# A change to a kernel

A Trainium2 kernel in raw Bass. Each change is traced through the code before it is run; then its result is given, and at the end why.

## The inputs

From the reference program:

~~~python
kernel_name = 'mk_macaron_d2_jaxref_r4_62ea2a'
~~~

The reference program's inputs, by name, type and shape:

~~~text
L0_attn_x: float32 [2, 2048, 256]
L0_attn_Wq: float32 [256, 256]
L0_attn_Wk: float32 [256, 256]
L0_attn_Wv: float32 [256, 256]
L0_attn_Wo: float32 [256, 256]
L0_ffn_gate_w: float32 [2, 256]
L0_ffn_w1: float32 [2, 256, 1024]
L0_ffn_b1: float32 [2, 1024]
L0_ffn_w2: float32 [2, 1024, 256]
L0_ffn_b2: float32 [2, 256]
L0_ffn_sw1: float32 [256, 1024]
L0_ffn_sb1: float32 [1024]
L0_ffn_sw2: float32 [1024, 256]
L0_ffn_sb2: float32 [256]
L1_attn_W_qkv: float32 [256, 256]
L1_attn_W_o: float32 [256, 256]
L1_ffn_w_gate: float32 [704, 256]
L1_ffn_w_up: float32 [704, 256]
L1_ffn_w_down: float32 [256, 704]
~~~

## The kernel

This version passes the check below. Parts that the changes do not touch are left out, as marked.

~~~python
import itertools
from contextlib import ExitStack
import concourse.bass as bass
from concourse import mybir
F32 = mybir.dt.float32
F32R = mybir.dt.float32r
BF16 = mybir.dt.bfloat16
I32 = mybir.dt.int32
U32 = mybir.dt.uint32
ALU = mybir.AluOpType
ACT = mybir.ActivationFunctionType
AX = mybir.AxisListType
P = 128
LN_EPS = 1e-5
CLIP = 1e-6
QB = 16
FP4_MAX = 6.0
SCALE_FLOOR = 1e-12
INV_MAX = 1.0 / FP4_MAX
BELOW = 1.0 - 2.0 ** -24
EXPONENT = 0x7F800000
MAGIC = 1.5 * 2.0 ** 22
STEP = 2.0 ** 22 - 4.0
class Event:
    def __init__(self, sem, by):
        self.sem, self.by, self.base = sem, by, 0
        self.up = (sem, by)
    def __call__(self, n):
        return self.sem, self.base + n * self.by
    def close(self, n):
        self.base += n * self.by
class Chain:
    def __init__(self, sem):
        self.sem, self.n = sem, 0
    def up(self):
        self.n += 1
        return self.sem, 1
    def now(self):
        return self.sem, self.n
def build_program(nc, A):
    x_in = A["L0_attn_x"]
    nb, L, D = x_in.shape
    T = nb * L // P
    TB = L // P
    KD = D // P
    NE = A["L0_ffn_w1"].shape[0] + 1
    H0 = A["L0_ffn_w1"].shape[2]
    C0 = H0 // P
    H1 = A["L1_ffn_w_gate"].shape[0]
    C1 = (H1 + P - 1) // P
    R1 = H1 - (C1 - 1) * P
    NH = 16
    DH = D // NH
    GT = 4
    G = T // GT
    GW = GT * P
# ... lines 57 to 60 left out
    with ExitStack() as ctx:
# ... lines 62 to 66 left out
        def sb(name, shape, dt=F32, scope=ctx):
            return scope.enter_context(nc.sbuf_tensor(name, shape, dt))
# ... lines 69 to 72 left out
        psum = ctx.enter_context(nc.psum_tensor("psum", [P, 8, 512], F32))
# ... lines 74 to 80 left out
        wgT = sb("wgT", [P, KD, H1])
        wuT = sb("wuT", [P, KD, H1])
# ... lines 83 to 85 left out
        dv = Chain(ctx.enter_context(nc.semaphore("vector_own")))
# ... lines 87 to 92 left out
        def tile_stats(e, t, ok=stats_ok):
            e.bn_stats(stats[:, t, :], x[:, t, :]).then_inc(*dv.up())
            e.wait_ge(*dv.now())
            e.bn_aggr(mv[:, t, :], stats[:, t, :]).then_inc(*ok.up)
        def normalise(e, t, out):
            return e.tensor_scalar(out, x[:, t, :], mv[:, t, 0:1], rstd[:, t:t + 1], ALU.subtract, ALU.mult)
        def std_of(e, t0, n):
            return e.activation(std[:, t0:t0 + n], mv[:, t0:t0 + n, 1], ACT.Sqrt, bias=eps[:, 0:1])
        def rstd_of(e, t0, n):
            e.reciprocal(rstd[:, t0:t0 + n], std[:, t0:t0 + n]).then_inc(*dv.up())
            e.wait_ge(*dv.now())
        def blocks(ap):
            return ap.rearrange("p (k j) -> p k j", j=QB)
        class Quantise:
            def __init__(self, src, n, np_, tmp, out, summed, done):
                self.src, self.n, self.np_, self.out, self.summed, self.done = src, n, np_, out, summed, done
                self.nbk = n // QB
                self.amax, self.s, self.rs = (tmp[0][:np_, i, :self.nbk] for i in range(3))
                self.y, self.c, self.r = (tmp[1][:np_, i, :n] for i in range(3))
            def spread(self, ap):
                return ap.unsqueeze(2).to_broadcast([self.np_, self.nbk, QB])
            def vector(self, e, step):
                if step > 0:
                    e.wait_ge(*self.at)
                if step == 0:
                    made = e.tensor_reduce(self.amax, blocks(self.src), AX.X, ALU.max, apply_absolute_value=True)
                if step == 1:
                    made = e.tensor_scalar(self.s, self.amax, INV_MAX, SCALE_FLOOR, ALU.mult, ALU.max)
                if step == 2:
                    made = e.reciprocal(self.rs, self.s)
                if step == 3:
                    made = e.scalar_tensor_tensor(out=blocks(self.y), in0=blocks(self.src), scalar=BELOW,
                                                  in1=self.spread(self.rs), op0=ALU.mult, op1=ALU.mult)
                if step == 4:
                    made = e.tensor_scalar(self.c.bitcast(I32), self.y.bitcast(I32), EXPONENT, None,
                                           ALU.bitwise_and)
                if step == 5:
                    made = e.tensor_scalar(self.c, self.c, 1.0, MAGIC, ALU.max, ALU.mult)
                if step == 6:
                    e.tensor_tensor(self.r, self.y, self.c, ALU.add).then_inc(*self.summed.up)
                    return
                made.then_inc(*dv.up())
                self.at = dv.now()
            def gpsimd(self, e):
                e.tensor_tensor(self.r, self.r, self.c, ALU.subtract).then_inc(*pl.up())
                e.wait_ge(*pl.now())
                e.tensor_tensor(blocks(self.out), blocks(self.r), self.spread(self.s),
                                ALU.mult).then_inc(*self.done.up)
# ... lines 141 to 146 stand in the diff
                    super().vector(e, step)
                if step == 3:
                    e.wait_ge(*self.at)
                    e.scalar_tensor_tensor(out=blocks(self.y), in0=blocks(self.src), scalar=BELOW,
                                           in1=self.spread(self.rs), op0=ALU.mult, op1=ALU.mult).then_inc(*self.scaled.up)
                if step == 4:
                    e.wait_ge(*self.magnitude(self.number + 1))
                    e.tensor_scalar(self.c, self.c, 1.5, STEP, ALU.max, ALU.mult).then_inc(*dv.up())
                    self.at = dv.now()
                if step == 5:
                    e.wait_ge(*self.at)
                    e.tensor_tensor(self.r, self.y, self.c, ALU.add).then_inc(*self.summed.up)
            def scalar(self, e):
                e.wait_ge(*self.scaled(self.number + 1))
                e.activation(self.c, self.y, ACT.Abs).then_inc(*self.magnitude.up)
        def constants():
            with nc.Block() as block:
                @block.vector
                def _(e):
                    e.memset(eps[:], LN_EPS).then_inc(*eps_ok.up)
                @block.gpsimd
                def _(e):
                    e.memset(wdT[R1:P, C1 - 1, :], 0.0).then_inc(*pl.up())
                    e.wait_ge(*pl.now())
                    e.memset(ident[:], 0.0).then_inc(*pl.up())
                    e.wait_ge(*pl.now())
                    e.affine_select(out=ident[:], in_=ident[:], compare_op=ALU.not_equal, fill=1.0, base=0,
                                    pattern=[[-1, P]], channel_multiplier=1).then_inc(*ident_ok.up)
                @block.sync
                def _(e):
                    e.dma_start(x[:, 0:GT, :], xin[:, 0:GT, :]).then_inc(*x_in_ok[0].up)
                @block.tensor
                def _(e):
                    e.wait_ge(*ident_ok(1))
                @block.scalar
                def _(e):
                    e.wait_ge(*eps_ok(1))
        def ffn0(tag):
            with ExitStack() as scope:
# ... lines 186 to 200 left out
                AB = [(1 + k // 4 % 2, 4 + k % 4 if k < 8 else k % 4) for k in range(16)]
# ... lines 202 to 212 left out
                XT = ring_of_pairs(scope, f"xT{tag}", [P, KD, GW], 2)
                HB = ring(scope, f"hid{tag}", [P, GW], 2)
# ... lines 215 to 253 left out
                prod, hid_ok, low_ok, down_ok, done = (event(f"f0_{n}") for n in ("prod", "hid", "low", "down", "done"))
# ... lines 255 to 307 left out
                with nc.Block() as block:
                    @block.sync
                    def _(e):
# ... lines 311 to 316 left out
                        for item in range(2, 29):
# ... lines 318 to 321 left out
                            if item < 10:
                                src = piece_src(0, item - 2)
                            elif item < 26:
                                src = piece_src(*AB[item - 10])
                            else:
                                src = (A["L0_ffn_sb2"].rearrange("(a d) -> a d", a=1), A["L0_ffn_b2"][0:1, :],
# ... lines 328 to 330 left out
                            else:
                                dst = out[:] if len(src.shape) == 2 else out[:].rearrange("p (c d) -> p c d", d=D)
                            e.dma_start(dst, src).then_inc(*raw_in[slot(item)].up)
# ... lines 334 to 342 left out
                        def rows_out(r):
                            e.wait_ge(*done(2 * (SF + r + 1)))
# ... lines 345 to 354 left out
                    def _(e):
                        def transposes(p, i):
                            n, slot = 2 * p + i, p % 2
                            psv = psum[:, 3, :].rearrange("p (k t n) -> p k t n", k=KD, t=2)
# ... lines 359 to 373 left out
                        def up(n):
                            p, c = divmod(n, C0)
                            r = routed_of(p)
                            if n >= 3:
                                e.wait_ge(*hid_ok(n - 2))
                            if c == 0:
                                e.wait_ge(*xlo(2 * p + 2))
                            if p == 0 and c % 4 == 0:
                                e.wait_ge(*piece_ok(0, 2 * (c // 4)))
                                e.wait_ge(*piece_ok(0, 2 * (c // 4) + 1))
                            if r is not None and r < G:
                                e.wait_ge(*copied(r * C0 + c + 1))
                                w = [WR[n % 2][:, v] for v in range(2)]
                            else:
                                w = [w1[:, v, 0 if r is None else NE - 1, :, c * P:(c + 1) * P] for v in range(2)]
                            for k in range(KD):
                                for j, (u, v) in enumerate(((0, 0), (0, 1), (1, 0))):
                                    m = e.matmul(psum[:, n % 3, :], w[u][:, k, :], XT[p % 2][v][:, k, :],
                                                 start=(k == j == 0), stop=(k == KD - 1 and j == 2))
                            m.then_inc(*prod.up)
                        def down(n, chosen):
                            p, c = divmod(n, C0)
                            r = routed_of(p)
                            ops = psum[:, 4 + p % 2 * 2:6 + p % 2 * 2, :]
# ... lines 398 to 401 left out
                            if c == 0 and p >= 2:
                                e.wait_ge(*done(2 * (p - 1)))
# ... lines 404 to 411 left out
                        def ranks(k):
                            e.wait_ge(*batch_ok(k + 1))
                            e.wait_ge(*xlo(2 if k == 0 else 2 * (RANK_STEP[k] // C0 + 1) + 2))
                            for t0, n in RUNS[k]:
                                e.matmul(psum[:, 3, t0:t0 + n], before[:], first[:, t0:t0 + n], start=(t0 == RUNS[k][0][0]),
                                         stop=False, skip_group_check=True)
                                m = e.matmul(psum[:, 3, t0:t0 + n], ones[:], ahead[:, t0:t0 + n], start=False,
                                             stop=True, skip_group_check=True)
                            if k == NB - 1:
                                m = e.matmul(psum[:, 3, T:T + 2], ones[:], total[:], start=False, stop=True,
                                             skip_group_check=True)
                            m.then_inc(*ranked.up)
                        def constant_rows(q):
# ... lines 425 to 428 left out
                            for c in range(4 * q, 4 * q + 4):
                                for j, (u, v) in enumerate(((0, 0), (0, 1), (1, 0))):
                                    m = e.matmul(psum[:, 3, c // C0 * D:(c // C0 + 1) * D],
# ... lines 432 to 437 left out
                        e.transpose(psum[:, 0, 0:NE * C0], RAW[1][0:NE * C0, 0:P],
# ... lines 439 to 464 left out
                    def _(e):
                        def evacuate(p, i):
# ... lines 467 to 470 left out
                            e.activation(XT[p % 2][0][:, :, 2 * i * P:2 * (i + 1) * P],
                                         psum[:, 3, :].rearrange("p (k n) -> p k n", k=KD),
# ... lines 473 to 476 left out
                        def hidden(n):
                            p, c = divmod(n, C0)
                            r = routed_of(p)
                            hid, hi = HB[n % 2], HS[n % 3][0]
# ... lines 481 to 492 left out
                            e.activation(hi[:], psum[:, n % 3, :], ACT.Relu, bias=bias)
                            e.activation(hid[:], psum[:, n % 3, :], ACT.Relu, bias=bias).then_inc(*hid_ok.up)
# ... lines 495 to 497 left out
                        def stage(k):
# ... lines 499 to 505 left out
                            e.activation(YO[1][:, k % GT, :], x[:, t, :], ACT.Identity, bias=nmr[:, t:t + 1],
                                         scale=rstd[:, t:t + 1]).then_inc(*staged.up)
                        def normal(g, i):
# ... lines 509 to 514 left out
                            for j in range(2 * i, 2 * i + 2):
                                t = g * GT + j
                                e.activation(XG[p % 2][:, j, :], x[:, t, :], ACT.Identity, bias=nmr[:, t:t + 1],
                                             scale=rstd[:, t:t + 1]).then_inc(*xn_ok.up)
                        e.wait_ge(*turned(1))
                        e.activation(b1[:].rearrange("p e c -> p (e c)"), psum[:, 0, 0:NE * C0], ACT.Copy).then_inc(
# ... lines 521 to 557 left out
                    def _(e):
                        def small(made):
                            made.then_inc(*dv.up())
                            e.wait_ge(*dv.now())
# ... lines 562 to 565 left out
                        def gates(t):
                            if tag == "a":
                                e.wait_ge(*stat_in(t + 1))
                            small(e.scalar_tensor_tensor(out=junk, in0=x[:, t, :], scalar=mv[:, t, 0:1], in1=gdiff,
                                                         op0=ALU.subtract, op1=ALU.mult, accum_out=gate[:, t:t + 1]))
# ... lines 571 to 574 left out
                        def shifts(t, n):
                            e.scalar_tensor_tensor(out=nmr[:, t:t + n], in0=mv[:, t:t + n, 0], scalar=-1.0,
                                                   in1=rstd[:, t:t + n], op0=ALU.mult, op1=ALU.mult).then_inc(*nmr_ok.up)
                        def batch(k):
                            last = RUNS[k - 1][-1][0] + RUNS[k - 1][-1][1] if k else 0
                            for t0, n in RUNS[k]:
# ... lines 581 to 583 left out
                                e.tensor_scalar(second[:, run], gate[:, run], 0.0, None, ALU.is_gt).then_inc(*dv.up())
                                small(e.tensor_scalar(first[:, run], gate[:, run], 0.0, None, ALU.is_le))
                                small(e.tensor_tensor_scan(sums[:, run], first[:, run], first[:, run], left, ALU.add, ALU.max))
                                e.tensor_tensor(ahead[:, run], sums[:, run], first[:, run], ALU.subtract).then_inc(*dv.up())
                                if k == NB - 1:
                                    small(e.tensor_copy(total[:], sums[:, t0 + n - 1:t0 + n].to_broadcast([P, 2])))
                                made = e.tensor_tensor(shift[:, run], second[:, run], place_of[:, run], ALU.mult)
                            made.then_inc(*batch_ok.up)
                        def positions(k):
                            e.wait_ge(*ranked(k + 1))
                            for t0, n in RUNS[k]:
                                run = slice(t0, t0 + n)
                                small(e.tensor_tensor(pos[:, run], psum[:, 3, run], shift[:, run], ALU.add))
                                if k == NB - 1:
                                    small(e.tensor_copy(nfirst[:], psum[:, 3, T:T + 1]))
                                made = e.tensor_copy(pos_i[:, run], pos[:, run])
                            made.then_inc(*pos_ok.up)
                        def routes():
                            q, high, more = cut[:, 0:1], cut[:, 1:2], cut[:, 2:3]
                            e.tensor_scalar(expert[:], limit, nfirst[:, 0:1], None, ALU.is_ge).then_inc(*dv.up())
                            small(e.tensor_scalar(below[:], limit, nfirst[:, 0:1], None, ALU.is_le))
                            small(e.tensor_reduce(cut[:, 3:4], below[:], AX.X, ALU.add))
                            e.tensor_scalar(high, cut[:, 3:4], float(GW), None, ALU.mult).then_inc(*dv.up())
                            e.tensor_scalar(q, cut[:, 3:4], float(GW), float(-GW), ALU.mult, ALU.add).then_inc(*dv.up())
                            small(e.tensor_scalar(more, cut[:, 3:4], float(-GW), float(T * P + GW), ALU.mult, ALU.add))
                            e.tensor_scalar(mixed_i[:], row_of, q, None, ALU.add).then_inc(*dv.up())
                            small(e.tensor_scalar(back[:], pos[:], high, more, ALU.is_lt, ALU.mult))
                            small(e.tensor_tensor(back[:], back[:], second[:], ALU.mult))
                            e.tensor_tensor(back_i[:], back[:], pos[:], ALU.add).then_inc(*route_ok.up)
                        def low_x(p, i):
# ... lines 614 to 616 left out
                            e.tensor_tensor(lo[:, :, cols], psum[:, 3, :].rearrange("p (k n) -> p k n", k=KD),
                                            hi[:, :, cols].bitcast(F32), ALU.subtract).then_inc(*xlo.up)
                        def split_low(item, dst, nth):
                            hi, lo = dst
                            e.wait_ge(*split_hi(nth))
                            e.tensor_tensor(lo, raw(item)[:], hi.bitcast(F32), ALU.subtract).then_inc(*split_vec.up)
                        def low(n):
                            hi, lo = HS[n % 3]
                            e.wait_ge(*hid_ok(n + 1))
                            e.tensor_tensor(lo[:], HB[n % 2][:], hi[:].bitcast(F32),
                                            ALU.subtract).then_inc(*low_ok.up)
                        def others():
                            e.wait_ge(*rows_used(1))
                            e.wait_ge(*b2_ok(3))
                            e.tensor_tensor(other[:, 0, :], psum[:, 3, D:2 * D], other[:, 0, :], ALU.add)
                            e.tensor_tensor(other[:, 1, :], psum[:, 3, 0:D], other[:, 1, :], ALU.add).then_inc(*other_ok.up)
                        def finish(p, chosen):
# ... lines 634 to 639 left out
                            for j in range(GT // 2):
                                ps = psum[:, 4 + p % 2 * 2 + j, :]
                                if g is None:
                                    ex = 1 if r == G else chosen[r]
                                    e.tensor_tensor(YO[r % 2][:, 2 * j:2 * j + 2, :], ps.rearrange("p (t d) -> p t d", d=D),
                                                    other[:, ex, :].unsqueeze(1).to_broadcast([P, 2, D]),
                                                    ALU.add).then_inc(*done.up)
                                else:
                                    t = g * GT + 2 * j
                                    pair = x[:, t:t + 2, :].rearrange("p t d -> p (t d)")
                                    e.scalar_tensor_tensor(out=pair, in0=ps, scalar=0.5, in1=pair, op0=ALU.mult,
                                                           op1=ALU.add).then_inc(*done.up)
                                    if g == G - 1:
                                        e.wait_ge(*done(2 * p + j + 1))
                                        tile_stats(e, t)
                                        tile_stats(e, t + 1)
                        def second_bias(i):
# ... lines 657 to 661 left out
                            else:
                                e.wait_ge(*b2_ok(i))
                                e.tensor_tensor(other[:], both, other[:], ALU.add).then_inc(*b2_ok.up)
                        def add_back(k):
                            t = BACK[k]
                            e.wait_ge(*back_in[k % (2 * GT)](k // (2 * GT) + 1))
                            if t // GT < G - 1:
                                e.wait_ge(*done(2 * (t // GT if t // GT < SF else t // GT + NR) + 2))
                            e.scalar_tensor_tensor(out=x[:, t, :], in0=YO[k // GT % 2][:, k % GT, :], scalar=0.5,
                                                   in1=x[:, t, :], op0=ALU.mult, op1=ALU.add).then_inc(*added.up)
# ... lines 672 to 675 left out
                        e.tensor_tensor(gdiff, RAW[0][:, D:2 * D], RAW[0][:, 0:D], ALU.subtract).then_inc(*gdiff_ok.up)
# ... lines 677 to 694 left out
                        e.tensor_tensor(b1rs[1][:], b1r[:], b1rs[0][:].bitcast(F32), ALU.subtract).then_inc(*lo_rows.up)
# ... lines 696 to 740 left out
                    def _(e):
                        def split(p):
# ... lines 743 to 746 left out
                            e.wait_ge(*pl.now())
                            e.tensor_tensor(lo, raw(item)[:], hi.bitcast(F32),
                                            ALU.subtract).then_inc(*split_pool.up)
                        def split_low(k):
                            hi, lo = piece_dst(*AB[k])
                            e.wait_ge(*split_hi(4 + k + 1))
                            e.tensor_tensor(lo, raw(10 + k)[:], hi.bitcast(F32),
                                            ALU.subtract).then_inc(*split_pool.up)
# ... lines 755 to 787 left out
                        e.wait_ge(*pl.now())
# ... lines 789 to 856 left out
                done.close(2 * PASSES)
# ... lines 858 to 870 left out
        def attn0():
            with ExitStack() as scope:
# ... lines 873 to 878 left out
                XN, XT = ring(scope, "axn", [P, D], 2), ring_of_pairs(scope, "axT", [P, D], 2)
                MN, QK = sb("amn", [P, 2, 2 * D], scope=scope), ring(scope, "aqk", [P, 2 * D], 4)
                V, QT = ring(scope, "av", [P, NH * V1 + VW - V1], 4), ring(scope, "aqT", [P, 2 * KD, P], 3)
                QE, AT = ring(scope, "aqe", [P, KD, 2, P], 2), ring(scope, "aat", [P, NH, P], 2)
                ST, DN = ring(scope, "ast", [P, KD, HPP, VW], 2), ring(scope, "adn", [P, 2, NH], 2)
# ... lines 884 to 886 left out
                qtmp = (sb("qw_b", [P, 3, H1 // QB], scope=scope), sb("qw_y", [P, 3, H1], scope=scope))
                gu = sb("gu_raw", [P, 2, C1, D], scope=scope)
                guq = ring(scope, "gu_q", [P, D], 2)
                dn = sb("dn_raw", [P, KD, H1], scope=scope)
                dnq = sb("dn_q", [P, H1], scope=scope)
                misc, pqk, pv, pqt = (psum[:, b, :] for b in range(4))
                pat, po = (psum[:, 4, :], psum[:, 5, :]), psum[:, 6, :]
                kv = psum[:, 7, 0:KD * HPP * V1].rearrange("p (k e) -> p k e", k=KD)
# ... lines 895 to 936 left out
                def four(at, q):
                    return at.rearrange("p (k r i) n -> p k r i n", k=KD, r=NH // 4)[:, :, q]
                def stage(n, lag):
                    return 0 <= n - lag < T
                with nc.Block() as block:
                    @block.sync
                    def _(e):
# ... lines 944 to 951 left out
                        for m, name in enumerate(("L1_ffn_w_gate", "L1_ffn_w_up")):
                            e.dma_start(gu[:, m, 0:C1 - 1, :],
                                        A[name][0:full, :].rearrange("(c p) i -> p c i", p=P)).then_inc(*gu_in[m].up)
                            e.dma_start(gu[0:R1, m, C1 - 1, :], A[name][full:H1, :]).then_inc(*gu_in[m].up)
                        e.dma_start(dn[:], A["L1_ffn_w_down"].rearrange("(o p) i -> p o i", p=P)).then_inc(*dn_in.up)
                    @block.tensor
                    def _(e):
# ... lines 959 to 1004 left out
                        def x_turn(t):
                            e.wait_ge(*xn_ok(t + 1))
                            spare(("x", t))
                            for k in range(KD):
                                m = e.transpose(misc[:, k * P:(k + 1) * P], XN[t % 2][:, k * P:(k + 1) * P], ident[:])
# ... lines 1010 to 1016 left out
                        def heads_product(t):
                            qt, st, at, v = QT[t % 3], ST[t % 2], AT[t % 2], V[t % 4]
# ... lines 1019 to 1029 left out
                            for h in range(NH):
                                r0 = h % 4 * VW
                                m = e.matmul(po[r0:r0 + VW, h // 4 * P:(h // 4 + 1) * P], v[:, h * V1:h * V1 + VW],
                                             at[:, h, :], start=False, stop=(h // 4 == NH // 4 - 1),
# ... lines 1034 to 1195 left out
                    def _(e):
                        def weights(n, second):
# ... lines 1198 to 1202 left out
                            if a < 2:
# ... lines 1204 to 1206 left out
                                q = Quantise(gu[0:rows, a, c, :], D, rows, qtmp, guq[c % 2][0:rows], wq_sum, wq_ok)
                            else:
                                e.wait_ge(*dn_in(1))
                                e.wait_ge(*wq_ok(CH + c))
                                q = Quantise(dn[:, c, :], H1, P, qtmp, dnq[:], wq_sum, wq_ok)
                            for step in range(7):
                                q.vector(e, step)
                        def divide(t):
                            pov, dnm = pqt.rearrange("p (h e) -> p h e", h=NH), DN[t % 2]
                            e.wait_ge(*oturn(t + 1))
                            e.tensor_scalar(dnm[:, 0, :], pov[:, :, DH], CLIP, None, ALU.max).then_inc(*dv.up())
                            e.wait_ge(*dv.now())
                            e.reciprocal(dnm[:, 1, :], dnm[:, 0, :]).then_inc(*dv.up())
                            e.wait_ge(*dv.now())
                            if t >= 2:
                                e.wait_ge(*misc_in(misc_use["o", t - 2] + 1))
                            e.tensor_tensor(AO[t % 2][:].rearrange("p (h e) -> p h e", h=NH), pov[:, :, 0:DH],
                                            dnm[:, 1, :].unsqueeze(2).to_broadcast([P, NH, DH]),
                                            ALU.mult).then_inc(*ao_ok.up)
                        def before(t):
# ... lines 1227 to 1235 left out
                            e.tensor_tensor(st[:, :, :, 0:V1], kv.rearrange("p k (h e) -> p k h e", h=HPP),
                                            hmask[:, :, 0:V1].unsqueeze(1).to_broadcast([P, KD, HPP, V1]),
                                            ALU.mult).then_inc(*st_ok.up)
                        def mask_scores(t, half):
# ... lines 1240 to 1243 left out
                            e.tensor_tensor(four(AT[t % 2], 2 * half), pat[0].rearrange("p (k i n) -> p k i n", k=KD, i=2),
                                            causal[:].unsqueeze(1).unsqueeze(1).to_broadcast([P, KD, 2, P]),
                                            ALU.mult).then_inc(*at_vec.up)
# ... lines 1247 to 1254 left out
                        for i in range(4):
                            hi, lo = ([w[:, :, i * D:(i + 1) * D] for w in wqkv0T] if i < 3 else [w[:] for w in wo0T])
                            e.wait_ge(*w_hi(i + 1))
                            e.tensor_tensor(lo, pat[i % 2].rearrange("p (k n) -> p k n", k=KD), hi.bitcast(F32),
                                            ALU.subtract).then_inc(*w_lo.up)
# ... lines 1260 to 1264 left out
                        for n in range(T + 8):
                            if stage(n, 1):
# ... lines 1267 to 1269 left out
                                e.tensor_tensor(lo[:], misc[:, 0:D], hi[:].bitcast(F32),
                                                ALU.subtract).then_inc(*misc_free.up)
                            if stage(n, 6):
                                divide(n - 6)
                            if stage(n, 0):
                                if n >= 2:
                                    e.wait_ge(*misc_in(misc_use["x", n - 2] + 1))
                                normalise(e, n, XN[n % 2][:]).then_inc(*xn_ok.up)
                            weights(n, False)
                            if stage(n, 8):
                                t = n - 8
                                e.wait_ge(*out_ok(t + 1))
                                e.tensor_tensor(x[:, t, :], pv[:, 0:D], x[:, t, :], ALU.add).then_inc(*u_ok.up)
                                e.wait_ge(*u_ok(t + 1))
                                tile_stats(e, t)
                            if stage(n, 7):
# ... lines 1286 to 1288 left out
                                e.tensor_tensor(lo[:], misc[:, 0:D], hi[:].bitcast(F32),
                                                ALU.subtract).then_inc(*misc_free.up)
# ... lines 1291 to 1303 left out
                            if stage(n, 2):
# ... lines 1305 to 1308 left out
                                e.scalar_tensor_tensor(out=QK[t % 4][:], in0=pqk, scalar=0.0, in1=MN[:, 1, :],
                                                       op0=ALU.max, op1=ALU.add).then_inc(*qk_ok.up)
                    @block.gpsimd
                    def _(e):
                        def weights(n, second):
# ... lines 1314 to 1318 left out
                            if a < 2:
# ... lines 1320 to 1323 left out
                                Quantise(gu[0:rows, a, c, :], D, rows, qtmp, guq[c % 2][0:rows], wq_sum, wq_ok).gpsimd(e)
                            else:
# ... lines 1326 to 1328 left out
                                Quantise(dn[:, c, :], H1, P, qtmp, dnq[:], wq_sum, wq_ok).gpsimd(e)
                        def mask_odd(t, half):
                            part = four(AT[t % 2], 2 * half + 1)
                            e.wait_ge(*at_act(2 * t + half + 1))
                            e.tensor_tensor(part, part, causal[:].unsqueeze(1).unsqueeze(1).to_broadcast([P, KD, 2, P]),
                                            ALU.mult).then_inc(*at_pool.up)
                        e.memset(one[:], 1.0).then_inc(*pl.up())
                        e.wait_ge(*pl.now())
# ... lines 1337 to 1341 left out
                        e.wait_ge(*pl.now())
# ... lines 1343 to 1346 left out
                        for n in range(T + 8):
                            weights(n, False)
                            if stage(n, 3):
# ... lines 1350 to 1353 left out
                                e.tensor_tensor(QE[t % 2][:], QT[t % 3][:, 0:KD, :].unsqueeze(2).to_broadcast([P, KD, 2, P]),
                                                pmask[:].unsqueeze(1).to_broadcast([P, KD, 2, P]),
                                                ALU.mult).then_inc(*qe_ok.up)
                            if stage(n, 4):
                                mask_odd(n - 4, 0)
                            weights(n, True)
                            if stage(n, 4):
                                mask_odd(n - 4, 1)
                for ev in (xn_ok, xhi, min_ok, exp_ok, v_ok, qk_ok, qkturn, qt_ok, st_ok, kv_ok, po_ok, os_ok, oturn,
                           ao_ok, aohi, out_ok, u_ok, stats_ok):
                    ev.close(T)
                std_ok.close(1)
        def ffn1(tag, store):
            with ExitStack() as scope:
                W1 = C1 * P
                XN, XQ = ring(scope, f"fxn{tag}", [P, D], 2), ring(scope, f"fxq{tag}", [P, D], 4)
                XT, SG = ring_of_pairs(scope, f"fxT{tag}", [P, D], 2), ring(scope, f"fsg{tag}", [P, H1], 2)
                HB, HQ = ring(scope, f"fh{tag}", [P, H1], 2), ring(scope, f"fhq{tag}", [P, W1], 3)
                HT = ring_of_pairs(scope, f"fhT{tag}", [P, W1], 2)
                TMH = [(sb(f"fqb{tag}{i}", [P, 3, H1 // QB], scope=scope), sb(f"fqy{tag}{i}", [P, 3, H1], scope=scope))
                       for i in range(2)]
                TMX = [(sb(f"fxb{tag}{i}", [P, 3, D // QB], scope=scope), sb(f"fxy{tag}{i}", [P, 3, D], scope=scope))
                       for i in range(2)]
                wg, wu, wd = ([sb(f"f{n}_{p}{tag}", shape, F32R, scope) for p in ("hi", "lo")]
# ... lines 1378 to 1383 stand in the diff
                AHEAD, LAG, BEFORE_HIDDEN = 3, 3, 8
                off_ok, nid_ok, pad_ok = event("f1_off"), event("f1_nid"), event("f1_pad")
                whi_ok, wlo_ok = event("f1_whi"), event("f1_wlo")
                xn_ok, xsum, xq_ok, xturn, xhi = (event(f"f1_{n}") for n in ("xn", "xsum", "xq", "xturn", "xhi"))
                xleft, xlo = event("f1_xleft"), event("f1_xlo")
                gate_ok, sg_ok, up_ok, h_ok = (event(f"f1_{n}") for n in ("gate", "sg", "up", "h"))
                hsum, hq_ok, hturn, hhi = (event(f"f1_{n}") for n in ("hsum", "hq", "hturn", "hhi"))
                hleft, hlo = event("f1_hleft"), event("f1_hlo")
                xy, xabs, hy, habs = (event(f"f1_{n}") for n in ("xy", "xabs", "hy", "habs"))
                down_ok, u_ok, out_ok = event("f1_down"), event("f1_u"), event("x_out", 16)
# ... lines 1394 to 1402 stand in the diff
                    return [s for pair in itertools.zip_longest(xs, hs) for s in pair if s is not None]
                with nc.Block() as block:
                    @block.tensor
                    def _(e):
                        def turn_x(t):
                            e.wait_ge(*xq_ok(t + 1))
                            if t:
                                e.wait_ge(*xlo(t))
                            for k in range(KD):
                                m = e.matmul(px[:, k * P:(k + 1) * P], XQ[t % 4][:, k * P:(k + 1) * P], ident[:],
                                             start=(k == 0), stop=False, is_transpose=True, skip_group_check=True)
                            m.then_inc(*xturn.up)
                        def left_x(t):
                            e.wait_ge(*xhi(t + 1))
                            e.matmul(px[:, 0:D], nident[:], XT[t % 2][0][:], start=False, stop=True,
                                     skip_group_check=True).then_inc(*xleft.up)
                        def product(t, ps, w):
                            xh, xl = XT[t % 2]
                            for j in range(2):
                                for k in range(KD):
# ... lines 1423 to 1431 left out
                        def turn_h(t):
                            e.wait_ge(*hq_ok(t + 1))
                            if t:
                                e.wait_ge(*hlo(t))
                            for c in range(C1):
                                tr = e.matmul(phf[:, c * P:(c + 1) * P], HQ[t % 3][:, c * P:(c + 1) * P], ident[:],
# ... lines 1438 to 1491 left out
                    def _(e):
                        def normal(t):
                            if t >= 2:
                                e.wait_ge(*xsum(t - 1))
                            e.activation(XN[t % 2][:], x[:, t, :], ACT.Identity, bias=offset[:, t:t + 1],
                                         scale=rstd[:, t:t + 1]).then_inc(*xn_ok.up)
# ... lines 1498 to 1546 left out
                    def _(e):
                        def residual(t):
                            e.wait_ge(*down_ok(t + 1))
                            e.scalar_tensor_tensor(out=x[:, t, :], in0=po[:, 0:D], scalar=0.5, in1=x[:, t, :],
                                                   op0=ALU.mult, op1=ALU.add).then_inc(*u_ok.up)
# ... lines 1552 to 1554 left out
                        def step_x(t, i):
                            if i == 0:
                                e.wait_ge(*xn_ok(t + 1))
                                if t >= 2:
                                    e.wait_ge(*xq_ok(t - 1))
# ... lines 1560 to 1562 left out
                        e.scalar_tensor_tensor(out=offset[:], in0=mv[:, :, 0], scalar=-1.0, in1=rstd[:], op0=ALU.mult,
                                               op1=ALU.mult).then_inc(*off_ok.up)
                        e.tensor_scalar(nident[:], ident[:], -1.0, None, ALU.mult).then_inc(*nid_ok.up)
# ... lines 1566 to 1570 left out
                        for t in range(T + LAG):
# ... lines 1572 to 1575 left out
                            for n in range(max(len(steps), BEFORE_HIDDEN) + 1):
                                if n == min(len(steps), BEFORE_HIDDEN) and t < T:
                                    e.wait_ge(*up_ok(t + 1))
                                    e.wait_ge(*sg_ok(t + 1))
                                    e.tensor_tensor(halves(HB[t % 2][:]), pu[:, :, 0:HW], halves(SG[t % 2][:]),
                                                    ALU.mult).then_inc(*h_ok.up)
                                if n < len(steps):
# ... lines 1583 to 1585 left out
                                    if what == "h":
                                        if i == 0 and t >= 3:
                                            e.wait_ge(*hq_ok(t - 2))
# ... lines 1589 to 1593 left out
                    def _(e):
                        def end_x(t):
                            e.wait_ge(*xsum(t + 1))
# ... lines 1597 to 1599 left out
                        def low_weights(n, w, full):
                            e.wait_ge(*whi_ok(n + 1))
                            e.tensor_tensor(w[1][:], full[:], w[0][:].bitcast(F32), ALU.subtract).then_inc(*wlo_ok.up)
                        for hq in HQ:
                            m = e.memset(hq[:, H1:], 0.0)
# ... lines 1605 to 1611 left out
                        for t in range(T + LAG):
                            if 1 <= t <= T:
                                m = t - 1
                                e.wait_ge(*hsum(m + 1))
# ... lines 1616 to 1628 left out
                for ev in (xn_ok, xsum, xq_ok, xturn, xhi, xleft, xlo, gate_ok, sg_ok, up_ok, h_ok, hsum, hq_ok, hturn,
                           hhi, hleft, hlo, xy, xabs, hy, habs, down_ok, u_ok):
# ... lines 1631 to 1637 left out
        def attn1():
            with ExitStack() as scope:
# ... lines 1640 to 1643 left out
                HG = 4
# ... lines 1645 to 1655 left out
                XN, XT = ring(scope, "sxn", [P, D], 2), sb("sxT", [P, KD, GW], scope=scope)
# ... lines 1657 to 1665 left out
                parts = nc.dram_tensor("q_parts", [2, D, L * nb], F32).ap()
                maxima = nc.dram_tensor("row_maxima", [UNITS, 2, NR, P], F32).ap()
                spare = [psum[:, i, :] for i in range(4)]
                st = [psum[:, 4 + i, :] for i in range(3)]
                po = psum[:, 7, :]
# ... lines 1671 to 1693 left out
                def plan():
# ... lines 1695 to 1703 left out
                    for u in range(UNITS):
# ... lines 1705 to 1713 left out
                        for jt in range(TB):
                            j = u * TB + jt
                            for step in ORDER:
                                if step[0] == "s":
                                    yield ("score", j, int(step[1]))
                                if step == "v" and j:
                                    yield ("pv", j - 1)
                                if step == "m":
# ... lines 1722 to 1749 left out
                with nc.Block() as block:
                    @block.sync
                    def _(e):
# ... lines 1753 to 1758 left out
                        for what in plan():
                            kind, *at = what
                            if kind == "parts":
                                b, g, o = at
# ... lines 1763 to 1766 left out
                            if kind == "stack":
                                n, part_of = at
# ... lines 1769 to 1775 left out
                                for dst, which in ((KS[n % 2], KEY), (QS[n % 2], QRY)):
                                    for j, part in enumerate(which):
                                        src = parts[part, g * HG * DH:(g + 1) * HG * DH, b * L:(b + 1) * L].rearrange(
                                            "(r i f) n -> i f r n", i=2, f=DH)[:, :, :, cols]
                                        for i in range(2):
                                            row = HALF * i + j * DH
                                            e.dma_start(dst[row:row + DH, :, cols].bitcast(F32), src[i]).then_inc(*stack_in[n % 2].up)
                            if kind == "extremes":
                                u = at[0]
# ... lines 1785 to 1795 left out
                    def _(e):
# ... lines 1797 to 1800 left out
                        for what in plan():
                            kind, *at = what
                            if kind == "turn":
                                b, t = at
# ... lines 1805 to 1807 left out
                                for k in range(KD):
                                    m = e.transpose(ps[:, k * P:(k + 1) * P], XN[n % 2][:, k * P:(k + 1) * P], ident[:])
                                m.then_inc(*pm_in.up)
                            if kind == "parts":
                                b, g, o = at
# ... lines 1813 to 1818 left out
                            if kind == "value":
                                b, t = at
# ... lines 1821 to 1825 left out
                            if kind == "max":
                                u, r = divmod(at[0], MPU)
# ... lines 1828 to 1836 left out
                            if kind == "extremes":
                                u = at[0]
# ... lines 1839 to 1841 left out
                            if kind == "score":
                                j, hq = at
# ... lines 1844 to 1855 left out
                            if kind == "pv":
                                j = at[0]
# ... lines 1858 to 1869 left out
                            if kind == "tail":
                                u = at[0]
# ... lines 1872 to 1876 left out
                            if kind == "ao":
                                b, t = at
# ... lines 1879 to 1884 left out
                            if kind == "wo":
                                b, t = at
# ... lines 1887 to 1893 left out
                    def _(e):
# ... lines 1895 to 1897 left out
                        for what in plan():
                            kind, *at = what
                            if kind == "turn":
                                b, t = at
# ... lines 1902 to 1908 left out
                            if kind == "parts":
                                b, g, o = at
# ... lines 1911 to 1914 left out
                            if kind == "value":
                                b, t = at
# ... lines 1917 to 1921 left out
                            if kind == "score":
                                j, hq = at
# ... lines 1924 to 1927 left out
                                e.activation(PR[j % 2][:, hq, :], st[s % 3], ACT.Exp,
                                             scale=float(DH) ** -0.5).then_inc(*exp_ok.up)
                            if kind == "end":
                                u = at[0]
# ... lines 1932 to 1935 left out
                            if kind == "ao":
                                b, t = at
# ... lines 1938 to 1945 left out
                    def _(e):
                        e.wait_ge(*std_ok(1))
                        rstd_of(e, 0, T)
                        for what in plan():
                            kind, *at = what
                            if kind == "norm":
                                n = at[0] * TB + at[1]
                                if n >= 2:
                                    e.wait_ge(*made(("turn", (n - 2) // TB, (n - 2) % TB)))
                                normalise(e, n, XN[n % 2][:]).then_inc(*xn_ok.up)
                            if kind == "parts":
                                b, g, o = at
                                e.wait_ge(*part0((b * IC + g) * KD + o + 1))
                                e.tensor_tensor(PART[o][:, 1, :], bank(what), PART[o][:, 0, :].bitcast(F32),
                                                ALU.subtract).then_inc(*pm_free[use[what] % 4].up)
                            if kind == "max":
# ... lines 1962 to 1968 left out
                                if r == MPU - 1:
                                    for k in range(4):
                                        e.wait_ge(*read(("max", at[0] - k)))
# ... lines 1972 to 1975 left out
                            if kind == "extremes":
# ... lines 1977 to 1981 left out
                                e.tensor_copy(MB[u % 2][:, 0, :], ps).then_inc(*dv.up())
                                e.wait_ge(*dv.now())
                                e.tensor_tensor(MB[u % 2][:, 1, :], ps, MB[u % 2][:, 0, :].bitcast(F32),
                                                ALU.subtract).then_inc(*pm_free[use[what] % 4].up)
                            if kind == "tail":
# ... lines 1987 to 1990 left out
                                e.reciprocal(RD[u % 2][:], w[:, :, :, DH]).then_inc(*dv.up())
                                e.wait_ge(*dv.now())
                                if b and g == 0:
                                    e.wait_ge(*made(("ao", b - 1, ic * GT + GT - 1)))
                                e.tensor_tensor(
# ... lines 1996 to 1998 left out
                                    ALU.mult).then_inc(*pm_free[use[what] % 4].up)
                            if kind == "wo":
# ... lines 2001 to 2003 left out
                                e.tensor_tensor(x[:, n, :], bank(what)[:, 0:D], x[:, n, :], ALU.add).then_inc(
# ... lines 2005 to 2008 left out
                    def _(e):
# ... lines 2010 to 2013 left out
                        e.wait_ge(*pl.now())
                        e.tensor_scalar(ones[:], ident[0:2, 0:1].to_broadcast([2, HALF]), 0.0, 1.0, ALU.mult,
                                        ALU.add).then_inc(*fill_ok.up)
# ... lines 2017 to 2044 left out
~~~

## The check

Each version is built for the chip and then run in the instruction-level simulator with its race detector on. The run must end, and the outputs must be finite and agree with the reference within bounds. A version can fail by a data race, a semaphore race, a deadlock, NaN or inf, wrong values, a read of memory that it has not written, or a refusal by the build. The simulator fills memory that was never written with NaN and refuses most reads of bytes that still belong to an earlier tile.

## Change 1, to the kernel above

~~~diff
--- before.py
+++ after.py
@@ -141,6 +141,9 @@
         class QuantiseFour(Quantise):
             def events(self, n, scaled, magnitude):
                 self.number, self.scaled, self.magnitude = n, scaled, magnitude
+                return self
+            def in_psum(self, ap):
+                self.amax, self.rs = (ap[:, i * self.nbk:(i + 1) * self.nbk] for i in range(2))
                 return self
             def vector(self, e, step):
                 if step < 3:
@@ -1378,6 +1381,9 @@
                               for n, shape in (("wg", [P, KD, H1]), ("wu", [P, KD, H1]), ("wd", [P, C1, D])))
                 nident = sb(f"fni{tag}", [P, P], F32R, scope)
                 offset = sb(f"foff{tag}", [P, T], scope=scope)
+                beside = psum[:, 7, D:2 * D]
+                aside_h = [beside[:, i * 2 * (H1 // QB):(i + 1) * 2 * (H1 // QB)] for i in range(2)]
+                aside_x = [beside[:, 4 * (H1 // QB) + i * 2 * (D // QB):4 * (H1 // QB) + (i + 1) * 2 * (D // QB)] for i in range(2)]
                 pg, pu, px, ph, po = psum[:, 0:2, :], psum[:, 2:4, :], psum[:, 4, :], psum[:, 5:7, :], psum[:, 7, :]
                 phf = ph.rearrange("p b n -> p (b n)")
                 HW = H1 // 2
@@ -1394,9 +1400,11 @@
                 def halves(ap):
                     return ap.rearrange("p (j n) -> p j n", j=2)
                 def quantise_x(t):
-                    return QuantiseFour(XN[t % 2][:], D, P, TMX[t % 2], XQ[t % 4][:], xsum, xq_ok).events(t, xy, xabs)
+                    return QuantiseFour(XN[t % 2][:], D, P, TMX[t % 2], XQ[t % 4][:], xsum, xq_ok).events(
+                        t, xy, xabs).in_psum(aside_x[t % 2])
                 def quantise_h(t):
-                    return QuantiseFour(HB[t % 2][:], H1, P, TMH[t % 2], HQ[t % 3][:, 0:H1], hsum, hq_ok).events(t, hy, habs)
+                    return QuantiseFour(HB[t % 2][:], H1, P, TMH[t % 2], HQ[t % 3][:, 0:H1], hsum, hq_ok).events(
+                        t, hy, habs).in_psum(aside_h[t % 2])
                 def order(t):
                     xs = [("x", i) for i in range(6)] if t + AHEAD < T else []
                     hs = [("h", i) for i in range(6)] if 1 <= t <= T else []
~~~

### Trace

1. The diff, hunk by hunk.
 - `QuantiseFour.in_psum` rebinds `self.amax` and `self.rs` to two adjacent runs of `nbk` columns of a given AP. `self.s`, `y`, `c`, `r` keep their SBUF buffers.
 - `ffn1` gains `beside = psum[:, 7, D:2 * D]`, cut into `aside_h[0..1]` and `aside_x[0..1]`.
 - `quantise_x(t)` uses `aside_x[t % 2]` and `quantise_h(t)` uses `aside_h[t % 2]`. No semaphore, wait or loop changes.

2. Do the slices fit? In `finish`, `ps.rearrange("p (t d) -> p t d", d=D)` beside `[P, 2, D]` makes 512 = 2D, so D = 256 and KD = 2. An x run needs 2 * 16 = 32 columns and an h run 2 * (H1 // 16). The total is 4 * (H1 // 16) + 64, within 256 when H1 // 16 <= 48. H1 is `A["L1_ffn_w_gate"].shape[0]`, 704 by the list of inputs. For C1 = 6 (H1 up to 768) it fits, and the slices are disjoint: h0, h1, x0, x1.

3. Are the operands legal?
 - Step 0 is `tensor_reduce` from SBUF to PSUM, F32, so a 4-byte write.
 - Step 1 reads `amax` in PSUM and writes `s` in SBUF.
 - Step 2 reads `s` and writes `rs` in PSUM.
 - Step 3 has `in0` in SBUF and `in1=self.spread(self.rs)` in PSUM, a single PSUM tensor input.
 - `gpsimd` of the parent reads `r`, `c`, `s`, and these all stay in SBUF. GpSimd therefore meets no PSUM operand. `scalar` touches `y` and `c` only.
 Operand rules raise nothing.

4. Is each byte written before it is read? `amax` is written in step 0 and read in step 1 after `e.wait_ge(*self.at)`. `rs` is written in step 2 and read in step 3 after the same kind of wait. Reuse at t + 2 is by VectorE alone, with many waits on `dv` in between. The data dependencies within the engine close.

5. Who else uses bank 7 in `ffn1`? `po` is `psum[:, 7, :]`. `residual(t)` waits `down_ok(t + 1)` and reads `po[:, 0:D]`, so the down product of TensorE writes columns 0..255 of bank 7 over all 128 partitions. The new buffers are columns 256..511 of the same bank and the same four quadrants. The bytes are disjoint. The Trainium skill's PSUM page says that two engines on one bank and quadrant at once collide even at disjoint columns, and that guarding must go by bank × quadrant.

6. Does anything keep VectorE's `amax`/`rs` accesses away from the down product? The loop is `for t in range(T + LAG)` with LAG = 3 and AHEAD = 3. `order(t)` gives x steps when t + 3 < T and h steps when 1 <= t <= T.
 - t = 0: x steps only; six of them touch `aside_x`. No down product is ready yet.
 - t = 1: h steps for tile 0, interleaved with x steps for tile 4. `hsum` for tile 0 rises at step 5. GpSimd then makes `hq_ok`, TensorE runs `turn_h(0)`, and `hhi` follows, after which down of tile 0 can start.
 - t = 2 and t = 3: VectorE runs step 0 to step 3 of h tiles 1 and 2 and x tiles 5 and 6, writing and reading bank 7. `residual` of tile 0 belongs to the lagged part, about iteration 3.
 So down of tile 0 falls in the stretch where VectorE is free to use bank 7.

7. Could an existing wait order them? VectorE's printed waits on these steps are `xn_ok`, `xq_ok(t - 1)`, `hq_ok(t - 2)`, `self.at` and `magnitude`. None follows the down product of the tile in flight. In the other direction, TensorE would have to wait, before down, on a count raised by the latest amax/rs steps. Reuse of `po` needs only `u_ok`, which concerns an earlier residual. The body of down is left out, but it predates the buffers, and waits on tile t's hidden path cannot cover x steps for t + 5 or h steps for t + 1 that VectorE issues later. Those steps have no back wait on down, so the pair stays unordered.

8. A middle trip, t = 8: VectorE runs x of tile 11 and h of tile 7, touching `aside_x[1]` and `aside_h[1]`, while down of tile 6 is due on TensorE. `residual(5)` orders only down of tile 5 before VectorE. The gap repeats on every trip. In the last trips (t > T) no x or h steps remain, so the tail is clean.

9. Other banks: `pg`, `pu`, `px`, `ph` occupy banks 0 to 6 and are untouched. Values would be right apart from the collision, because a `start` flag on down clears written-bits, not data, and VectorE reads do not depend on those bits.

10. Weighing: space, legality and initialisation close. The unordered use of bank 7 by TensorE (down product) and VectorE (amax/rs in steps 0 to 3) does not. The first failure forecast is a PSUM bank conflict reported as a data race.

Verdict before the run: it fails with a data race (chance of passing: 12 in 100).

### Result

The version failed with a data race.

~~~text
PsumBankConflict: PSUM bank conflict (core 0): PE WRITE(psum) and the earlier DVE READ(psum) both use PSUM bank 7, partitions 0-31, and nothing orders them: the earlier instruction is DVE instruction #1505 and engine PE is only synchronized with DVE instructions through #1493.
Prior Instruction I-21791 : DVE TensorScalarPtr wait:S[vector_own]>=463 out=[dt.float32@fqya0_set:[[2112, 128], [1, 704]]] in=[dt.float32@fha0_set:[[704, 128], [1, 704]], 0.9999999403953552, dt.float32@psum_set+3884:[[4096, 128], [1, 44], [0, 16]]] op0=AluOpType.mult reverse0=False op1=AluOpType.mult reverse1=False apply_transpose=False is_tensor_scalar_addr=False is_scalar_tensor_tensor=True is_tensor_tensor_scan=False negate_second_output=False  update:S[f1_hy]++1
Current Instruction I-19094 :  PE Matmult wait:S[f1_wlo]>=3 out=[dt.float32@psum_set+3584:[[4096, 128], [1, 256]]] in=[dt.float32r@fwd_hia_set:[[1536, 128], [1, 256]], dt.float32r@fhTa_hi0_set:[[768, 128], [1, 128]]] start_tensor_calc=True stop_tensor_calc=False tile_size=(128, 128) tile_position=(0, 0) 
~~~

## Trying a fix

Steps 6 and 7 found it: #1505 is step 3 of an even h tile, reading `rs` at 3884 = 3584 + 256 + 44, against a down matmul at 3584. VectorE must wait for the lagged down product before its bank 7 steps.

~~~diff
--- before.py
+++ after.py
@@ -1582,4 +1582,6 @@
                             steps = order(t)
                             made_x[(t + AHEAD) % 2], qh = quantise_x(t + AHEAD), quantise_h(t - 1)
+                            if LAG <= t <= T:
+                                e.wait_ge(*down_ok(t - LAG + 1))
                             for n in range(max(len(steps), BEFORE_HIDDEN) + 1):
                                 if n == min(len(steps), BEFORE_HIDDEN) and t < T:
~~~

Steps 0 to 3 of trip t now follow down of tile t - 3. Down of tile t - 2 likely waits for `u_ok` of residual t - 3, after those steps. PE's bound #1493 fits the `h_ok` product of trip 2, twelve instructions before #1505, so down of tile 0 should need nothing from trip 3. The risk is a deadlock if the left-out TensorE order differs later, or another unordered pair in the tail. Chance of passing: 77 in 100.

The patched version deadlocked.

~~~text
DeadlockException: Deadlock detected!
simulate(): machine quiescent with 23 timeline(s) still parked — deadlock:
  core 0 I-19107: parked on DeviceAcquire { device: Engine { engine: PE, component: WAIT_STAGE }, role: OTHER, parts: DeviceParts { mask: 65535, mode: 0 } }
  core 0 I-19107: parked on SemWait { wait: SyncWait { sync_type: semaphore, id: 216, ant_name: Some("f1_xhi"), wait_mode: sem_ge_imm, wait_value: Some(5), wait_reg: None }, receive_overhead_ns: 29 }
  core 0 I-19109: parked on DeviceAcquire { device: Engine { engine: PE, component: WAIT_STAGE }, role: OTHER, parts: DeviceParts { mask: 65535, mode: 0 } }
  core 0 I-19110: parked on DeviceAcquire { device: Engine { engine: PE, component: WAIT_STAGE }, role: OTHER, parts: DeviceParts { mask: 65535, mode: 0 } }
[cut]
~~~

### A second try, on top of the first

The first try named the right race, but its patch made a cycle. I-19107 waits for `f1_xhi` at 5, which is `left_x(4)`, thirteen numbers after I-19094, so it likely sits inside the down product of tile 0. ScalarE likely reaches that `xhi` only after an Abs fed by trip 3, while VectorE's trip 3 waited for that down product. The printed message is cut and shows no VectorE line. Bank 7 thus needs a wait on TensorE ahead of down, which is not printed. Bank 4 has printed writers, `turn_x` and `left_x`, and uses columns 0 to 255; the buffers need 4 * 44 + 4 * 16 = 240. So `turn_x(n)` must wait for the last `xy` and `hy` touches of trip n - 1, and trip t for `xlo(t + 1)`.

~~~diff
--- before.py
+++ after.py
@@ -1382,5 +1382,5 @@
                 nident = sb(f"fni{tag}", [P, P], F32R, scope)
                 offset = sb(f"foff{tag}", [P, T], scope=scope)
-                beside = psum[:, 7, D:2 * D]
+                beside = psum[:, 4, D:2 * D]
                 aside_h = [beside[:, i * 2 * (H1 // QB):(i + 1) * 2 * (H1 // QB)] for i in range(2)]
                 aside_x = [beside[:, 4 * (H1 // QB) + i * 2 * (D // QB):4 * (H1 // QB) + (i + 1) * 2 * (D // QB)] for i in range(2)]
@@ -1415,4 +1415,7 @@
                         def turn_x(t):
                             e.wait_ge(*xq_ok(t + 1))
+                            e.wait_ge(*xy(min(t + AHEAD, T)))
+                            if t >= 2:
+                                e.wait_ge(*hy(t - 1))
                             if t:
                                 e.wait_ge(*xlo(t))
@@ -1582,6 +1585,6 @@
                             steps = order(t)
                             made_x[(t + AHEAD) % 2], qh = quantise_x(t + AHEAD), quantise_h(t - 1)
-                            if LAG <= t <= T:
-                                e.wait_ge(*down_ok(t - LAG + 1))
+                            if t < T:
+                                e.wait_ge(*xlo(t + 1))
                             for n in range(max(len(steps), BEFORE_HIDDEN) + 1):
                                 if n == min(len(steps), BEFORE_HIDDEN) and t < T:
~~~

Steps 0 to 3 of trip t fall between `xlo(t + 1)` and `turn_x(t + 1)`, so TensorE's writes and ScalarE's likely reads of `px` lie outside them. The product of tile t needs `XT` of tile t anyway, before its `up_ok` lets VectorE go on. The risk is a deadlock: `turn_x(0)` now waits for three `xy` counts, and ScalarE's left-out order may put `xhi` of tile 0 before a later Abs, or `turn_x` may stand too early in a trip. Chance of passing: 66 in 100.

The patched version passed the check.

The run confirms that the bank 7 conflict is gone and the added waits close no cycle; the patched version was not run on a chip. It cures the fault for hidden and x tiles alike, keeping `amax` and `rs` in PSUM, but in bank 4. It gives up the overlap of `turn_x` with the previous trip's steps 0 to 3. Both tries guessed at left-out orders, and no run tested each wait alone.

## Why change 1 failed

The deciding rule, in the message and in the Trainium skill's PSUM page, is ordering by bank and quadrant: two engines need an order even where their bytes are disjoint. Before the change these lines were protected by place. `amax` and `rs` lay in SBUF, in `TMH` and `TMX`, and the only printed VectorE access to bank 7 in `ffn1` was `residual`, behind `down_ok`.

The first try points to a second rule, though its cut message prints no VectorE line: a wait on a product is safe only if nothing up to the end of that product depends on what the waiting engine does next. That the down product can start does not show that it can finish.

On a chip, overlapping accesses raise `PSUM_COLLISION` and can return wrong `rs` values; how often they would overlap is not run.

The trace in hindsight. Steps 5 to 7 decided it. Step 6 is false in "six of them touch `aside_x`": only steps 0 to 3 touch it, four of six. Steps 7 and 8 name the wrong pairs, by one trip. PE was synchronized through #1493, which by the printed step order lies after steps 0 to 3 of trip 2, so down of tile 0 was already ordered after h tile 1 and x tile 5. The open pair is down of tile t with trip t + 3, that is h tile t + 2 and x tile t + 6; in trip 8 it is down of tile 5, not of tile 6. A `residual(5)` that comes after the steps of trip 8 does not order them. The result confirms the width of step 2: 44 blocks give 4 * 44 + 64 = 240 columns, within 256. Step 7's "Reuse of `po` needs only `u_ok`" and step 6's timing of `residual` rested on left-out lines; the message confirms the missing order for a hidden tile. The x-tile pair was not reported, and the patched version orders it with the same waits.

To carry over. When scratch data moves into unused columns of a PSUM bank, list every other engine that accesses that bank and quadrant, and find a semaphore path that orders each pair of accesses, in both directions where they repeat; disjoint columns are not enough. Before adding a wait, check that the awaited work can finish without anything that the waiting engine does after the wait.
